# Splitting the first attention weight into high and low parts during the last key/value tile, with the final four tiles unrolled on the Scalar and Vector engines

A Trainium2 kernel in raw Bass, reviewed for correctness before it was run.

## The reference

~~~python
import numpy as np
import jax
import jax.numpy as jnp
def _softmax(x, axis=-1):
    return jax.nn.softmax(x, axis=axis)
def _gelu(x):
    return jax.nn.gelu(x, approximate=True)
def _silu(x):
    return jax.nn.silu(x)
def _sigmoid(x):
    return jax.nn.sigmoid(x)
def _layernorm(x, axis=-1, eps=1e-05):
    m = jnp.mean(x, axis=axis, keepdims=True)
    v = jnp.var(x, axis=axis, keepdims=True)
    return (x - m) / jnp.sqrt(v + eps)
def _scatter_add(tgt, idx, src, axis=0):
    return tgt.at[idx].add(src)
def _segment_sum(src, seg, n):
    return jax.ops.segment_sum(src, seg, n)
kernel_name = 'mk_flamingo_gated_d1_seqx_r8_923132'
def setup_inputs(seed: int=0):
    np.random.seed(seed)
    _w = jnp.asarray
    def _rec_inputs():
        import jax
        import jax.numpy as jnp
        _rk = jax.random.key(seed)
        x = -0.0002928 + 1 * jax.random.normal(jax.random.fold_in(_rk, 1), (32, 64, 512), jnp.float32)
        _lenS = 64 - jax.random.randint(jax.random.fold_in(_rk, 7), (32,), 0, max(1, 64 // 4) + 1, jnp.int32)
        _lenS2 = 64 - jax.random.randint(jax.random.fold_in(_rk, 8), (32,), 0, max(1, 64 // 4) + 1, jnp.int32)
        _ctx_4096P = jax.random.normal(jax.random.fold_in(_rk, 11), (32, 16, 512), jnp.float32)
        _ctx_4096c = jax.random.dirichlet(jax.random.fold_in(_rk, 511), 0.3 * jnp.ones((16,), jnp.float32), (32, 64))
        _ctx_4096t = jnp.einsum('bsk,bkd->bsd', _ctx_4096c, _ctx_4096P)
        _ctx_4096t = _ctx_4096t * jax.lax.rsqrt(jnp.mean(jnp.square(_ctx_4096t)) + 1e-12) * 0.953939
        ctx_4096 = -2.8382e-05 + 0.999851 * (_ctx_4096t + 0.3 * jax.random.normal(jax.random.fold_in(_rk, 611), (32, 64, 512), jnp.float32))
        _validS = jnp.arange(64)[None, :] < _lenS[:, None]
        _validS2 = jnp.arange(64)[None, :] < _lenS2[:, None]
        _causal = jnp.tril(jnp.ones((64, 64), dtype=bool))
        mask_1x1xSxS2_ff0 = jnp.where(jnp.ones((1, 1, 64, 64), dtype=bool), 0.0, -1000000000.0).astype(jnp.float32)
        _g = jax.random.normal(jax.random.fold_in(_rk, 9001), (2, 1), jnp.float32)
        _g = jnp.sign(_g) * jnp.maximum(jnp.abs(_g), 1.0) + (_g == 0) * 1.0
        g_xattn = _g[0]
        g_ffn = _g[1]
        return (x, ctx_4096, mask_1x1xSxS2_ff0, g_xattn, g_ffn)
    x, ctx_4096, mask_1x1xSxS2_ff0, g_xattn, g_ffn = _rec_inputs()
    def _L0_xattn_setup():
        import jax, jax.numpy as jnp
        import numpy as np
        B, Q, K, D = (1, 128, 6404, 512)
        H, KVH, HD = (32, 8, 128)
        GROUPS = H // KVH
        EPS = 1e-05
        def _rmsnorm(x, w):
            xf = x.astype(jnp.float32)
            var = jnp.mean(xf * xf, axis=-1, keepdims=True)
            return (xf * jax.lax.rsqrt(var + EPS)).astype(x.dtype) * w
        key = jax.random.key(seed)
        ks = jax.random.split(key, 8)
        s = 0.02
        return {'hidden_states': jax.random.normal(ks[0], (B, Q, D), jnp.float32), 'cross_attention_states': jax.random.normal(ks[1], (B, K, D), jnp.float32), 'attention_mask': jnp.zeros((B, 1, Q, K), jnp.float32), 'Wq': jax.random.normal(ks[2], (H * HD, D), jnp.float32) * s, 'Wk': jax.random.normal(ks[3], (KVH * HD, D), jnp.float32) * s, 'Wv': jax.random.normal(ks[4], (KVH * HD, D), jnp.float32) * s, 'Wo': jax.random.normal(ks[5], (D, H * HD), jnp.float32) * s, 'q_norm_w': jnp.ones((HD,), jnp.float32), 'k_norm_w': jnp.ones((HD,), jnp.float32)}
    _L0_xattn_all = _L0_xattn_setup()
    _L0_xattn_in = {k: v for k, v in _L0_xattn_all.items() if k in ('Wq', 'Wk', 'Wv', 'Wo', 'q_norm_w', 'k_norm_w')}
    del _L0_xattn_all
    def _L0_ffn_setup():
        import jax, jax.numpy as jnp
        import numpy as np
        HIDDEN = 512
        MOE_INTER = 128
        SHARED_INTER = 512
        NUM_EXPERTS = 16
        TOP_K = 2
        def _moe_forward(x, gate_w, w_gate_up, w_down, shared_w_gate_up, shared_w_down):
            orig_shape = x.shape
            x2 = x.reshape(-1, orig_shape[-1])
            gu_s = x2 @ shared_w_gate_up.T
            g_s, u_s = jnp.split(gu_s, 2, axis=-1)
            shared_out = jax.nn.silu(g_s) * u_s @ shared_w_down.T
            logits = x2 @ gate_w.T
            probs = jax.nn.softmax(logits, axis=-1)
            topk_vals, topk_idx = jax.lax.top_k(probs, TOP_K)
            topk_vals = topk_vals / jnp.sum(topk_vals, axis=-1, keepdims=True)
            combine = jnp.sum(jax.nn.one_hot(topk_idx, NUM_EXPERTS, dtype=x2.dtype) * topk_vals[..., None], axis=1)
            gu = jnp.einsum('th,eih->eti', x2, w_gate_up)
            g, u = jnp.split(gu, 2, axis=-1)
            act = jax.nn.silu(g) * u
            out_e = jnp.einsum('eti,ehi->eth', act, w_down)
            moe_out = jnp.einsum('eth,te->th', out_e, combine)
            return (moe_out + shared_out).reshape(orig_shape)
        key = jax.random.key(seed)
        ks = jax.random.split(key, 6)
        s = 0.02
        hidden_states = jax.random.normal(ks[0], (2, 256, HIDDEN), dtype=jnp.float32)
        gate_w = jax.random.normal(ks[1], (NUM_EXPERTS, HIDDEN), dtype=jnp.float32) * s
        w_gate_up = jax.random.normal(ks[2], (NUM_EXPERTS, 2 * MOE_INTER, HIDDEN), dtype=jnp.float32) * s
        w_down = jax.random.normal(ks[3], (NUM_EXPERTS, HIDDEN, MOE_INTER), dtype=jnp.float32) * s
        shared_w_gate_up = jax.random.normal(ks[4], (2 * SHARED_INTER, HIDDEN), dtype=jnp.float32) * s
        shared_w_down = jax.random.normal(ks[5], (HIDDEN, SHARED_INTER), dtype=jnp.float32) * s
        return {'hidden_states': hidden_states, 'gate_w': gate_w, 'w_gate_up': w_gate_up, 'w_down': w_down, 'shared_w_gate_up': shared_w_gate_up, 'shared_w_down': shared_w_down}
    _L0_ffn_all = _L0_ffn_setup()
    _L0_ffn_in = {k: v for k, v in _L0_ffn_all.items() if k in ('gate_w', 'w_gate_up', 'w_down', 'shared_w_gate_up', 'shared_w_down')}
    del _L0_ffn_all
    return {'x': x, 'ctx_4096': ctx_4096, 'mask_1x1xSxS2_ff0': mask_1x1xSxS2_ff0, 'g_xattn': g_xattn, 'g_ffn': g_ffn, 'L0_xattn_Wq': _L0_xattn_in['Wq'], 'L0_xattn_Wk': _L0_xattn_in['Wk'], 'L0_xattn_Wv': _L0_xattn_in['Wv'], 'L0_xattn_Wo': _L0_xattn_in['Wo'], 'L0_xattn_q_norm_w': _L0_xattn_in['q_norm_w'], 'L0_xattn_k_norm_w': _L0_xattn_in['k_norm_w'], 'L0_ffn_gate_w': _L0_ffn_in['gate_w'], 'L0_ffn_w_gate_up': _L0_ffn_in['w_gate_up'], 'L0_ffn_w_down': _L0_ffn_in['w_down'], 'L0_ffn_shared_w_gate_up': _L0_ffn_in['shared_w_gate_up'], 'L0_ffn_shared_w_down': _L0_ffn_in['shared_w_down']}
def reference(x, ctx_4096, mask_1x1xSxS2_ff0, g_xattn, g_ffn, L0_xattn_Wq, L0_xattn_Wk, L0_xattn_Wv, L0_xattn_Wo, L0_xattn_q_norm_w, L0_xattn_k_norm_w, L0_ffn_gate_w, L0_ffn_w_gate_up, L0_ffn_w_down, L0_ffn_shared_w_gate_up, L0_ffn_shared_w_down):
    import jax
    import jax.numpy as jnp
    def _L0_xattn_ref(hidden_states, cross_attention_states, attention_mask, Wq, Wk, Wv, Wo, q_norm_w, k_norm_w):
        import jax, jax.numpy as jnp
        import numpy as np
        B, Q, K, D = (1, 128, 6404, 512)
        H, KVH, HD = (32, 8, 128)
        GROUPS = H // KVH
        EPS = 1e-05
        def _rmsnorm(x, w):
            xf = x.astype(jnp.float32)
            var = jnp.mean(xf * xf, axis=-1, keepdims=True)
            return (xf * jax.lax.rsqrt(var + EPS)).astype(x.dtype) * w
        bsz, q_len, _ = hidden_states.shape
        kv_len = cross_attention_states.shape[1]
        q = (hidden_states @ Wq.T).reshape(bsz, q_len, H, HD).transpose(0, 2, 1, 3)
        k = (cross_attention_states @ Wk.T).reshape(bsz, kv_len, KVH, HD).transpose(0, 2, 1, 3)
        v = (cross_attention_states @ Wv.T).reshape(bsz, kv_len, KVH, HD).transpose(0, 2, 1, 3)
        q = _rmsnorm(q, q_norm_w)
        k = jnp.repeat(k, GROUPS, axis=1)
        v = jnp.repeat(v, GROUPS, axis=1)
        k = _rmsnorm(k, k_norm_w)
        scale = 1.0 / np.sqrt(HD)
        scores = jnp.einsum('bhqd,bhkd->bhqk', q, k) * scale
        scores = scores + attention_mask[:, :, :, :kv_len]
        probs = jax.nn.softmax(scores.astype(jnp.float32), axis=-1).astype(q.dtype)
        out = jnp.einsum('bhqk,bhkd->bhqd', probs, v)
        out = out.transpose(0, 2, 1, 3).reshape(bsz, q_len, H * HD)
        return out @ Wo.T
    def _L0_ffn_ref(hidden_states, gate_w, w_gate_up, w_down, shared_w_gate_up, shared_w_down):
        import jax, jax.numpy as jnp
        import numpy as np
        HIDDEN = 512
        MOE_INTER = 128
        SHARED_INTER = 512
        NUM_EXPERTS = 16
        TOP_K = 2
        def _moe_forward(x, gate_w, w_gate_up, w_down, shared_w_gate_up, shared_w_down):
            orig_shape = x.shape
            x2 = x.reshape(-1, orig_shape[-1])
            gu_s = x2 @ shared_w_gate_up.T
            g_s, u_s = jnp.split(gu_s, 2, axis=-1)
            shared_out = jax.nn.silu(g_s) * u_s @ shared_w_down.T
            logits = x2 @ gate_w.T
            probs = jax.nn.softmax(logits, axis=-1)
            topk_vals, topk_idx = jax.lax.top_k(probs, TOP_K)
            topk_vals = topk_vals / jnp.sum(topk_vals, axis=-1, keepdims=True)
            combine = jnp.sum(jax.nn.one_hot(topk_idx, NUM_EXPERTS, dtype=x2.dtype) * topk_vals[..., None], axis=1)
            gu = jnp.einsum('th,eih->eti', x2, w_gate_up)
            g, u = jnp.split(gu, 2, axis=-1)
            act = jax.nn.silu(g) * u
            out_e = jnp.einsum('eti,ehi->eth', act, w_down)
            moe_out = jnp.einsum('eth,te->th', out_e, combine)
            return (moe_out + shared_out).reshape(orig_shape)
        return _moe_forward(hidden_states, gate_w, w_gate_up, w_down, shared_w_gate_up, shared_w_down)
    x = x + jnp.tanh(g_xattn[0]) * _L0_xattn_ref(_layernorm(x, axis=-1), ctx_4096, mask_1x1xSxS2_ff0, L0_xattn_Wq, L0_xattn_Wk, L0_xattn_Wv, L0_xattn_Wo, L0_xattn_q_norm_w, L0_xattn_k_norm_w)
    x = x + jnp.tanh(g_ffn[0]) * _L0_ffn_ref(_layernorm(x, axis=-1), L0_ffn_gate_w, L0_ffn_w_gate_up, L0_ffn_w_down, L0_ffn_shared_w_gate_up, L0_ffn_shared_w_down)
    return x
_drawn_inputs = setup_inputs
def setup_inputs(seed=0):
    import zlib
    import numpy as np
    out = dict(_drawn_inputs(seed))
    spreads = {'L0_xattn_q_norm_w': (1.0, 0.6), 'L0_xattn_k_norm_w': (1.0, 0.6)}
    factors = {'L0_ffn_gate_w': 3.747, 'L0_ffn_w_gate_up': 3.513, 'L0_ffn_w_down': 3.511}
    for name, (base, spread) in spreads.items():
        noise = np.random.default_rng([zlib.crc32(name.encode()), seed]).standard_normal(out[name].shape)
        drawn = base * np.exp(spread * noise) if base else spread * noise
        out[name] = jnp.asarray(drawn.astype(out[name].dtype))
    for name, factor in factors.items():
        out[name] = (out[name] * factor).astype(out[name].dtype)
    return out
~~~

## The kernel before

This version passed the check below.

Parts that the change does not touch are left out, as marked.

~~~python
from contextlib import ExitStack
import numpy as np
import concourse.bass as bass
from concourse import mybir
F32 = mybir.dt.float32
F32R = mybir.dt.float32r
BF16 = mybir.dt.bfloat16
I32 = mybir.dt.int32
U32 = mybir.dt.uint32
ALU = mybir.AluOpType
ACT = mybir.ActivationFunctionType
AX = mybir.AxisListType.X
P = 128
B, S, D = 32, 64, 512
T = B * S
KD = D // P
H, KVH, HD = 32, 8, 128
HG = H // KVH
NT = T // P
CT = 2 * P
NC = T // CT
CB = CT // S
STEPS = KVH * NC
E, EI = 16, 128
SI = 512
NB = (2 * T + E * (P - 1)) // P + 1
NBX = NB + 2
EPS = 1e-5
KV_PIECES = ((0, 1024), (1024, 2048), (2048, 4096), (4096, 6144), (6144, 8192))
def build(nc, x, ctxT, wk, wv, w_att, w_shd, mask, g_x, g_f, q_w, k_w, gate, w_gu, w_dn, out):
    kbuf = nc.dram_tensor("kbuf", [STEPS, P, CT], F32, kind="Internal").ap()
    vbuf = nc.dram_tensor("vbuf", [STEPS, P, CT], F32, kind="Internal").ap()
    h2buf = nc.dram_tensor("h2buf", [T, D], F32, kind="Internal").ap()
    ybuf = nc.dram_tensor("ybuf", [NB * P, D], F32, kind="Internal").ap()
    slotbuf = nc.dram_tensor("slotbuf", [NB * P, 1], I32, kind="Internal").ap()
# ... lines 36 to 39 left out
    with ExitStack() as ctx:
        def sb(name, shape, dt=F32, stack=ctx):
            return stack.enter_context(nc.sbuf_tensor(name, shape, dt))
        def sem(name):
            return ctx.enter_context(nc.semaphore(name))
# ... lines 45 to 65 left out
        with ExitStack() as a:
            W = [[sb(f"w{p}{'hl'[q]}", [P, 4096], F32R, a) for q in range(2)] for p in range(2)]
# ... lines 68 to 151 left out
        PS = [ctx.enter_context(nc.psum_tensor(f"ps{q}", [P, 512], F32)) for q in range(8)]
# ... lines 153 to 200 left out
        def _(sp):
# ... lines 202 to 235 left out
            sp.wait_ge(k_stored, 16 * NT + 16)
            sp.wait_ge(w_hi, 8)
            sp.wait_ge(w_lo, 8)
            sp.dma_start(kt[:].rearrange("p b t -> p (b t)"), kbuf[0]).then_inc(kt_in, 16)
            sp.dma_start(vt[:].rearrange("p b t -> p (b t)"), vbuf[0]).then_inc(vt_in, 16)
            sp.dma_start(graw[:], gate).then_inc(g_in, 16)
            def next_loads(i, x_tiles=None):
                sp.wait_ge(s_done, i + 1)
                sp.dma_start(kt[:].rearrange("p b t -> p (b t)"), kbuf[i + 1]).then_inc(kt_in, 16)
                sp.wait_ge(v_split, 2 * i + 2)
                sp.dma_start(vt[:].rearrange("p b t -> p (b t)"), vbuf[i + 1]).then_inc(vt_in, 16)
                if x_tiles is not None:
                    x_tiles()
                sp.wait_ge(w_hi, i + 8)
                sp.wait_ge(w_lo, i + 8)
                sp.dma_start(wraw[:], w_att[i + NC]).then_inc(wr_in, 16)
            with sp.Fori(0, STEPS - NC) as i:
# ... lines 253 to 257 left out
            with sp.Fori(0, NC - 3) as t:
# ... lines 259 to 262 left out
                next_loads(t + STEPS - NC + 2, x_tiles)
            sp.wait_ge(w_hi, STEPS + 7)
            sp.wait_ge(w_lo, STEPS + 7)
            sp.dma_start(wraw[:], w_att[STEPS - 1 + NC]).then_inc(wr_in, 16)
            sp.wait_ge(pT_done, STEPS)
# ... lines 268 to 284 left out
            def load_gate_up(c):
                sp.wait_ge(gu_done, 8 * c + 8)
                sp.dma_start(wgu[:, bass.ds(4 * c, 4), :],
                             w_gu[bass.ds(4 * c, 4)].rearrange("e p n -> p e n")).then_inc(wgu_in, 16)
            with sp.Fori(0, 3) as c:
                load_gate_up(c)
# ... lines 291 to 305 left out
        def _(pool):
# ... lines 307 to 325 left out
            with pool.Fori(0, NT) as n:
                pool.wait_ge(ln_var, n + 1)
                pool.tensor_tensor(rs1[:], ve1[:], mhalf[:, 0:1], ALU.pow).then_inc(ln_rt, 1)
                pool.wait_ge(k_var, n + 1)
                pool.tensor_tensor(kr[:], kv_[:], mhalf[:, 0:KVH], ALU.pow).then_inc(k_rt, 1)
            pool.wait_ge(kvw_lo, len(KV_PIECES))
            pool.memset(accf[:, 4096:8192], 0.0).then_inc(acc_zero, 1)
            pool.wait_ge(w_hi, 8)
            pool.wait_ge(w_lo, 8)
            pool.wait_ge(v_stored, 16 * NT + 16)
            pool.wait_ge(k_stored, 16 * NT + 16)
            pool.memset(onec[:], 1.0).then_inc(acc_zero, 1)
            for t in (ah, al):
                pool.memset(t[:, 1].rearrange("p h b s -> p (h b s)").bitcast(F32), 0.0).then_inc(acc_zero, 1)
            pool.memset(accf[:, 0:4096], 0.0).then_inc(acc_zero, 1)
            def split_squares(j):
                flat = lambda t: t.rearrange("p b h s -> p (b h s)")
                part = [flat(sqb[:, z, 0]) for z in range(3)]
                pool.wait_ge(q_sq, 2 * j + 1)
                pool.wait_ge(sq_b1, 2 * j + 1)
                pool.tensor_tensor(flat(sq[:, 0]), flat(sq[:, 0]), part[0], ALU.subtract).then_inc(sq_pool, 1)
                pool.wait_ge(sq_pool, 3 * j + 1)
                pool.sem_inc(pool_mark, 1)
                pool.tensor_copy(part[1], flat(sq[:, 0])).then_inc(sq_pool, 1)
                pool.wait_ge(sq_pool, 3 * j + 2)
                pool.tensor_tensor(part[2], flat(sq[:, 0]), part[1], ALU.subtract).then_inc(sq_pool, 1)
            def inverse_root(j):
                pool.wait_ge(q_var, j + 1)
                pool.tensor_tensor(qr[:], qv[:], mhalf[:, 0:8], ALU.pow).then_inc(q_rt, 1)
            with pool.Fori(0, STEPS) as j:
# ... lines 356 to 361 left out
                pool.wait_ge(v_split, 2 * j + 1)
                pool.tensor_tensor(vhl[1][:], vt[:], vhl[0][:], ALU.subtract).then_inc(v_split, 1)
            for z in range(2):
                ts = slice(z * 8, z * 8 + 8)
                pool.wait_ge(var3, z + 1)
                pool.tensor_tensor(rs3[:, ts], ve3[:, ts], mhalf[:, 0:8], ALU.pow).then_inc(rt3, 1)
            pool.wait_ge(shd_hi, 1)
            pool.wait_ge(o_done, 2 * STEPS + 1)
            pool.tensor_tensor(W[1][0][:, 2048:4096], draw[:], W[1][0][:, 0:2048], ALU.subtract).then_inc(shd_lo, 1)
            pool.wait_ge(slot_ok, 1)
            pool.wait_ge(zero_st, 16)
            for s in range(2):
                for n in range(NT):
                    pool.indirect_dma_start(slotbuf, bass.IndirectOffsetOnAxis(sli[:, s, n:n + 1], 0),
                                            tok[:, n:n + 1], None).then_inc(scat, 16)
            pool.wait_ge(sidx_ok, 1)
            for q in range(4):
                pool.wait_ge(h2_stored[q], 16 * (NT // 4) + 16)
            with pool.Fori(0, NBX // 2) as m:
                for q in range(2):
                    b = 2 * m + q
                    pool.wait_ge(xgT_done, b + 1)
                    pool.tensor_copy(icur[q][:], sidx[:, bass.ds(b, 1)]).then_inc(ic_ok, 1)
                    pool.wait_ge(ic_ok, b + 1)
                    pool.sem_inc(pool_mark, 1)
                    pool.indirect_dma_start(xg[q][:], None, h2buf,
                                            bass.IndirectOffsetOnAxis(icur[q][:, 0:1], 0)).then_inc(xg_in[q], 16)
            pool.wait_ge(y_st[0], 16 * (NB // 2) + 16)
            pool.wait_ge(y_st[1], 16 * (NB // 2) + 16)
            for n in range(NT):
                if n >= 4:
                    pool.wait_ge(add2, n - 3)
                for s, (y, y_in) in enumerate(((y1, y1_in), (y2, y2_in))):
                    pool.indirect_dma_start(y[n % 4][:], None, ybuf,
                                            bass.IndirectOffsetOnAxis(sli[:, s, n:n + 1], 0)).then_inc(y_in[n % 4], 16)
        def pv_view(bp, b2):
            return PS[4 + b2][:, bp * 256:(bp + 1) * 256].rearrange("p (h s) -> p h s", s=S)
# ... lines 399 to 403 left out
        def _(pe):
# ... lines 405 to 407 left out
            pe.sem_inc(pv_done, 2)
            def kv_half(j, cp, tt):
                for k in range(KD):
                    if j == 0 and k % 2 == 0:
# ... lines 412 to 417 left out
            with pe.Fori(0, NC // 2) as m:
                for cp in range(2):
                    for tt in range(2):
                        c = 2 * m + cp
                        n = 4 * m + 2 * cp + tt
                        if tt == 0:
                            pe.wait_ge(ctx_hi, c + 1)
                            pe.wait_ge(ctx_lo, c + 1)
                        for j in range(2):
                            if j == 1:
                                pe.wait_ge(kvw_lo, 3)
                            pe.wait_ge(kn_done, 2 * n + 1 + j)
                            kv_half(j, cp, tt).then_inc(k_done, 1)
                        for j in range(2):
                            pe.wait_ge(kvw_lo, j + 4)
                            pe.wait_ge(v_evac, 2 * n + 1 + j)
                            kv_half(2 + j, cp, tt).then_inc(v_done, 1)
                        pe.wait_ge(h_done, n + 1)
                        for k in range(KD):
                            mm = pe.transpose(PS[6][:, k * P:(k + 1) * P], h1[:, k * P:(k + 1) * P], ident[:])
                        mm.then_inc(hT_done, 1)
                        for j in range(2):
                            pe.wait_ge(kn_done, 2 * n + 3 + j)
                            pe.wait_ge(kT_evac, 2 * n + 1 + j)
                            for q in range(4):
                                mm = pe.transpose(PS[4 + j][:, q * P:(q + 1) * P], kn[:, 4 * j + q, :], ident[:])
                            mm.then_inc(kT_done, 1)
            def q_head(hp, h, chunk, w):
                for k in range(KD):
# ... lines 447 to 501 left out
            def step(i, chunk_q, w_q, w_o, w_before, q_ready, o_ready):
                if q_ready is not None:
                    pe.wait_ge(w_lo, q_ready)
                pe.wait_ge(sq_b1, 2 * i + 1)
                q_head(0, 0, chunk_q, w_q)
# ... lines 507 to 516 left out
                project_out(1, w_before, (3,))
                pe.wait_ge(w_lo, o_ready)
                pe.wait_ge(a_hi, 4 * i + 6)
                pe.wait_ge(a_lo, 4 * i + 6)
                pe.wait_ge(acc_done, 2 * i + 2)
                project_out(0, w_o, (0, 1, 2, 3))
            pe.wait_ge(w_lo, 4)
            for hp in range(2):
                q_head(hp, 0, 0, W[0])
# ... lines 526 to 528 left out
            q_sums(0)
            def group(i0, p, last=False):
                step(i0, 1, W[p], W[p], W[1 - p], None, i0 + 8)
                with pe.Fori(0, NC - 2) as t:
# ... lines 533 to 645 left out
            def expert_gate_up(b, q, e, ks):
# ... lines 647 to 650 left out
                if ks[-1] == KD - 1:
                    mm.then_inc(eg_done, 1)
            def expert_of(b, early=False):
                e = pe.value_load(ebi[0:1, bass.ds(b, 1)], min_val=0, max_val=E - 1)
                if early:
# ... lines 656 to 663 left out
                          start=True, stop=True).then_inc(ed_done, 1)
            gate_up(3, 3, (0,))
            pe.wait_ge(act_f, 17)
            expert_T(0, 0)
            expert_T(1, 1)
            gate_up(3, 3, (1,))
            pe.wait_ge(wdn_in, 16)
            pe.wait_ge(wgu_in, 48)
            pe.wait_ge(act_f, 18)
            e0 = expert_of(0, early=True)
            pe.wait_ge(xgT_evac, 1)
            expert_gate_up(0, 0, e0, range(KD))
            def expert_step(b, q, early=False):
                expert_T(b + 2, q)
                e = expert_of(b + 1, early)
                pe.wait_ge(xgT_evac, b + 2)
                expert_gate_up(b + 1, 1 - q, e, (0, 1))
                pe.wait_ge(e_act, b + 1)
                pe.transpose(PS[4][:, 0:P], acte[:], ident[:]).then_inc(eT_done, 1)
                expert_gate_up(b + 1, 1 - q, e, (2, 3))
                expert_down(b, q)
            for b in range(2):
                expert_step(b, b, early=True)
            pe.wait_ge(wgu_in, 64)
            with pe.Fori(1, NB // 2) as m:
                for q in range(2):
                    expert_step(2 * m + q, q)
            pe.wait_ge(ye_ok, NB + 2)
            pe.wait_ge(eT_evac, NB)
            pe.wait_ge(sidx_ok, 1)
            for it in range(4):
                down(3, it)
        @block.scalar
        def _(act):
            act.sem_inc(v_evac, 2)
            act.sem_inc(kT_evac, 2)
            act.sem_inc(a_hi, 4)
            act.wait_ge(ctx_in, 16)
            act.copy(c_hi[0][:], craw[:]).then_inc(ctx_hi, 1)
            for z, (c0, c1) in enumerate(KV_PIECES):
                act.wait_ge(kvw_in[z], 16)
                act.copy(W[c0 // 4096][0][:, c0 % 4096:c0 % 4096 + c1 - c0], accf[:, c0:c1]).then_inc(kvw_hi, 1)
            act.wait_ge(setup_in, 96)
            act.activation(tg[:], gcol[:], ACT.Tanh).then_inc(const_act, 1)
            act.wait_ge(const_dve, 1)
            with act.Fori(0, NC // 2) as m:
                for cp in range(2):
                    for tt in range(2):
                        c = 2 * m + cp
                        n = 4 * m + 2 * cp + tt
                        if tt == 1:
                            act.wait_ge(ctx_in, 16 * c + 32)
                            act.copy(c_hi[1 - cp][:], craw[:]).then_inc(ctx_hi, 1)
                        for j in range(2):
                            act.wait_ge(k_done, 2 * n + 1 + j)
                            act.activation(ksq[:, j].rearrange("p g d -> p (g d)"), PS[j][:],
                                           ACT.Square).then_inc(k_sq, 1)
                        act.wait_ge(v_stored, 16 * n + 16)
                        for j in range(2):
                            act.wait_ge(v_done, 2 * n + 1 + j)
                            act.copy(vo[:, j * 512:(j + 1) * 512], PS[2 + j][:]).then_inc(v_evac, 1)
                        act.wait_ge(hT_done, n + 1)
                        act.copy(hT[:, bass.ds(c, 1), 0, :, tt * P:(tt + 1) * P].rearrange("p a k t -> p (a k) t"),
                                 PS[6][:].rearrange("p (k t) -> p k t", k=KD)).then_inc(hT_hi, 1)
                        act.wait_ge(k_stored, 16 * n + 16)
                        for j in range(2):
                            act.wait_ge(kT_done, 2 * n + 1 + j)
                            act.activation(ko[:, 4 * j:4 * j + 4, :].rearrange("p g t -> p (g t)"), PS[4 + j][:],
                                           ACT.Copy, scale=wqk[:, 0:1]).then_inc(kT_evac, 1)
            act.wait_ge(w0_in, 16)
            for s in range(8):
                act.copy(W[0][0][:, s * 512:(s + 1) * 512], accf[:, s * 512:(s + 1) * 512]).then_inc(w_hi, 1)
            act.wait_ge(v_stored, 16 * NT + 16)
            act.wait_ge(k_stored, 16 * NT + 16)
            act.wait_ge(w_lo, 8)
            act.wait_ge(g_in, 16)
            act.wait_ge(const_dve, 2)
            act.copy(g_hl[:, :, 0:E], graw[:].rearrange("p (k e) -> p k e", k=KD)).then_inc(g_hi_ok, 1)
            q_view = lambda hp: PS[hp][:].rearrange("p (h b s) -> p b h s", h=2, b=CB)
            def q_out(hp, j):
                act.wait_ge(q_done, 2 * j + 1 + hp)
                act.copy(qs[:, hp], q_view(hp)).then_inc(q_copy, 1)
            def squares(hp, j):
                act.wait_ge(ss_done, j + 1)
                act.activation(sq[:, hp], q_view(hp), ACT.Square).then_inc(q_sq, 1)
                act.activation(sqb[:, 0, hp], q_view(hp), ACT.Square).then_inc(sq_b1, 1)
            def squares_2(j):
                act.wait_ge(sq_r, j + 1)
                act.copy(sqb[:, 1, 1], sq[:, 1]).then_inc(sq_b2, 1)
            def exps(j):
                for hp in range(2):
                    act.wait_ge(s_sub, 2 * j + 1 + hp)
                    act.activation(pb[:, CB * hp:CB * hp + CB, :], pb[:, CB * hp:CB * hp + CB, :], ACT.Exp).then_inc(
                        s_exp, 1)
            for hp in range(2):
                q_out(hp, 0)
                squares(hp, 0)
            squares_2(0)
            exps(0)
            def probs_hi(i):
                act.wait_ge(pT_done, i + 1)
                for bp in range(2):
                    act.copy(pt[0][:, bp, :], PS[2 + bp][:, 0:HG * S]).then_inc(pT_hi, 1)
            def a_hi_tile(i, bp):
                if bp == 1:
                    act.wait_ge(o_done, 2 * i + 1)
                    act.wait_ge(a_lo, 4 * i + 6)
                for b2 in range(2):
                    act.wait_ge(pv_done, 2 * i + 3 + b2)
                    act.copy(ah[:, bp, :, b2, :], pv_view(bp, b2)).then_inc(a_hi, 1)
            def split_slice(i, w, sl):
                act.wait_ge(wr_in, 16 * i + 16)
                act.copy(w[0][:, bass.ds(sl * 512, 512)] if not isinstance(sl, int) else
                         w[0][:, sl * 512:(sl + 1) * 512], wraw[:]).then_inc(w_hi, 1)
            def act_step(i, w, sl):
                act.wait_ge(s_done, i + 1)
                q_out(0, i + 1)
# ... lines 781 to 802 left out
            act.wait_ge(shd_in, 16)
            act.copy(W[1][0][:, 0:2048], draw[:]).then_inc(shd_hi, 1)
            for n in range(NT):
                act.wait_ge(h2T_done, n + 1)
                act.copy(hT[:, n // 2, 0, :, (n % 2) * P:(n % 2 + 1) * P],
                         PS[n % 4][:].rearrange("p (k t) -> p k t", k=KD)).then_inc(h2T_hi, 1)
                if n + 4 < NT:
# ... lines 810 to 812 left out
                    act.activation(h2[n % 4][:], acc[:, n + 4, :], ACT.Identity, bias=nb3[:, n + 4:n + 5],
                                   scale=rs3[:, n + 4:n + 5]).then_inc(h2_act, 1)
            for c in range(4):
                act.wait_ge(lg_done, c + 1)
                act.copy(lgT[:, c * 512:(c + 1) * 512], PS[4 + c][0:E, :]).then_inc(lg_evac, 1)
                act.copy(lgT2[:, c * 512:(c + 1) * 512], PS[4 + c][2 * E:3 * E, :]).then_inc(lg_evac, 1)
            def silu_split(c, first=False):
                for it in range(4):
                    act.wait_ge(gu_done, 8 * c + 2 * it + 1)
                    act.wait_ge(act_f, 4 * c + it + 2)
                    act.activation(sgt[0][:], PS[2 * (it % 2)][:], ACT.Silu).then_inc(sil, 1)
                    if first and it == 0:
                        act.wait_ge(rt_sub, 1)
                        act.activation(rb[:], ra[:], ACT.Exp).then_inc(rt_exp, 1)
                    act.wait_ge(act_f, 4 * c + it + 3)
                    act.copy(W[1][1][:, it * 512:(it + 1) * 512], aft[0][:]).then_inc(act_hi, 1)
            silu_split(0, first=True)
            with act.Fori(1, 4) as c:
                silu_split(c)
            def xT_out(b, q):
                act.wait_ge(xgT_done, b + 3)
                act.copy(xgT[q][:].rearrange("p k t -> p (k t)"), PS[q][:]).then_inc(xgT_evac, 1)
            def silu(b, q):
                act.wait_ge(eg_done, b + 1)
                act.activation(sge[:], PS[2 + q][:, 0:EI], ACT.Silu).then_inc(e_sil, 1)
            act.wait_ge(gu_done, 32)
            xT_out(0, 0)
            xT_out(1, 1)
            silu(0, 0)
            with act.Fori(0, NB // 2) as m:
                for q in range(2):
                    b = 2 * m + q
                    act.wait_ge(eg_done, b + 1)
                    xT_out(b + 2, q)
                    act.wait_ge(e_act, b + 1)
                    silu(b + 1, 1 - q)
        @block.vector
        def _(dve):
            dve.sem_inc(kn_done, 2)
            dve.sem_inc(a_lo, 4)
            dve.sem_inc(acc_done, 2)
            dve.sem_inc(act_f, 2)
            dve.sem_inc(sh_done, 4)
            dve.sem_inc(ye_ok, 2)
            dve.wait_ge(ctx_hi, 1)
            dve.tensor_tensor(c_lo[0][:], craw[:], c_hi[0][:], ALU.subtract).then_inc(ctx_lo, 1)
            for z, (c0, c1) in enumerate(KV_PIECES):
                dve.wait_ge(kvw_hi, z + 1)
                cs = slice(c0 % 4096, c0 % 4096 + c1 - c0)
                dve.tensor_tensor(W[c0 // 4096][1][:, cs], accf[:, c0:c1], W[c0 // 4096][0][:, cs],
                                  ALU.subtract).then_inc(kvw_lo, 1)
            dve.wait_ge(setup_in, 96)
            dve.tensor_tensor(wqk[:], qkw[:, 0:1], qkw[:, 1:2], ALU.mult).then_inc(const_dve, 1)
            with dve.Fori(0, NC // 2) as m:
                for cp in range(2):
                    for tt in range(2):
                        c = 2 * m + cp
                        n = 4 * m + 2 * cp + tt
                        dve.wait_ge(x_in, 16 * n + 16)
                        dve.bn_stats(st1[:], xt[tt][:]).then_inc(ln_st, 1)
                        dve.wait_ge(ln_st, n + 1)
                        dve.sem_inc(dve_mark, 1)
                        dve.bn_aggr(mv1[:], st1[:]).then_inc(ln_mv, 1)
                        dve.wait_ge(ln_mv, n + 1)
                        dve.tensor_scalar(ve1[:], mv1[:, 1:2], EPS, None, ALU.add).then_inc(ln_var, 1)
                        if tt == 1:
                            dve.wait_ge(ctx_hi, c + 2)
                            dve.tensor_tensor(c_lo[1 - cp][:], craw[:], c_hi[1 - cp][:],
                                              ALU.subtract).then_inc(ctx_lo, 1)
                        dve.wait_ge(ln_rt, n + 1)
                        dve.tensor_scalar(h1[:], xt[tt][:], mv1[:, 0:1], rs1[:, 0:1], ALU.subtract,
                                          ALU.mult).then_inc(h_done, 1)
                        dve.wait_ge(k_sq, 2 * n + 2)
                        dve.tensor_reduce(kss[:], ksq[:].rearrange("p j g d -> p (j g) d"), AX,
                                          ALU.add).then_inc(k_ss, 1)
                        dve.wait_ge(k_ss, n + 1)
                        dve.tensor_scalar(kv_[:], kss[:], 1.0 / HD, EPS, ALU.mult, ALU.add).then_inc(k_var, 1)
                        dve.wait_ge(k_rt, n + 1)
                        for j in range(2):
                            dve.tensor_tensor(kn[:, 4 * j:4 * j + 4, :],
                                              PS[j][:].rearrange("p (g d) -> p g d", d=HD),
                                              kr[:, 4 * j:4 * j + 4].unsqueeze(2).to_broadcast([P, 4, HD]),
                                              ALU.mult).then_inc(kn_done, 1)
                        dve.wait_ge(hT_hi, n + 1)
                        ts = slice(tt * P, (tt + 1) * P)
                        dve.tensor_tensor(hT[:, bass.ds(c, 1), 1, :, ts].rearrange("p a k t -> p (a k) t"),
                                          PS[6][:].rearrange("p (k t) -> p k t", k=KD),
                                          hT[:, bass.ds(c, 1), 0, :, ts].rearrange("p a k t -> p (a k) t"),
                                          ALU.subtract).then_inc(hT_lo, 1)
            for s in range(8):
                dve.wait_ge(w_hi, s + 1)
                cs = slice(s * 512, (s + 1) * 512)
                dve.tensor_tensor(W[0][1][:, cs], accf[:, cs], W[0][0][:, cs], ALU.subtract).then_inc(w_lo, 1)
            def squares_rest(j):
                dve.wait_ge(sq_b1, 2 * j + 2)
                dve.wait_ge(q_sq, 2 * j + 2)
                dve.tensor_tensor(sq[:, 1], sq[:, 1], sqb[:, 0, 1], ALU.subtract).then_inc(sq_r, 1)
            def squares_last(j):
                dve.wait_ge(sq_r, j + 1)
                dve.wait_ge(sq_b2, j + 1)
                dve.tensor_tensor(sqb[:, 2, 1], sq[:, 1], sqb[:, 1, 1], ALU.subtract).then_inc(sq_b3, 1)
            def add_out(count, bp, tile):
                dve.wait_ge(o_done, count)
                dst = accf[:, bass.ds(tile * D, D)] if not isinstance(tile, int) else \
                    accf[:, tile * D:(tile + 1) * D]
                dve.tensor_tensor(dst, PS[6 + bp][:], dst, ALU.add).then_inc(acc_done, 1)
            def a_rest(i, bp):
                for b2 in range(2):
                    dve.wait_ge(a_hi, 4 * i + 5 + 2 * bp + b2)
                    dve.tensor_tensor(al[:, bp, :, b2, :], pv_view(bp, b2), ah[:, bp, :, b2, :],
                                      ALU.subtract).then_inc(a_lo, 1)
            def softmax(j, *meanwhile):
                per_row = lambda t: t[:].unsqueeze(2).to_broadcast([P, 8, S])
                dve.wait_ge(ss_done, j + 2)
                dve.tensor_scalar(qv[:], PS[2][:, 0:8], HD * EPS, None, ALU.add).then_inc(q_var, 1)
                half = lambda t, hp: t[:, CB * hp:CB * hp + CB, :]
                half_row = lambda t, hp: t[:, CB * hp:CB * hp + CB].unsqueeze(2).to_broadcast([P, CB, S])
                if meanwhile:
                    meanwhile[0]()
                dve.wait_ge(q_rt, j + 1)
                dve.wait_ge(s_done, j + 1)
                dve.tensor_tensor(pb[:], PS[3][:].rearrange("p (b s) -> p b s", s=S), per_row(qr),
                                  ALU.mult).then_inc(s_scaled, 1)
                dve.wait_ge(s_scaled, j + 1)
                dve.tensor_tensor(pb[:], pb[:], maskb[:].unsqueeze(1).to_broadcast([P, 8, S]),
                                  ALU.add).then_inc(s_masked, 1)
                dve.wait_ge(s_masked, j + 1)
                dve.tensor_reduce(mx[:], pb[:], AX, ALU.max).then_inc(s_max, 1)
                dve.wait_ge(s_max, j + 1)
                for hp in range(2):
                    dve.tensor_tensor(half(pb, hp), half(pb, hp), half_row(mx, hp), ALU.subtract).then_inc(s_sub, 1)
                if meanwhile:
                    meanwhile[1]()
                dve.wait_ge(s_exp, 2 * j + 2)
                dve.tensor_reduce(sm[:], pb[:], AX, ALU.add).then_inc(s_sum, 1)
                dve.wait_ge(s_sum, j + 1)
                dve.reciprocal(rc[:], sm[:]).then_inc(s_rcp, 1)
                dve.wait_ge(s_rcp, j + 1)
                for hp in range(2):
                    dve.tensor_tensor(half(pb, hp), half(pb, hp), half_row(rc, hp), ALU.mult).then_inc(p_ready, 1)
            def probs_lo(i):
                for bp in range(2):
                    dve.wait_ge(pT_hi, 2 * i + 1 + bp)
                    dve.tensor_tensor(pt[1][:, bp, :], PS[2 + bp][:, 0:HG * S], pt[0][:, bp, :],
                                      ALU.subtract).then_inc(pT_evac, 1)
            def slice_lo(i, w, sl):
                dve.wait_ge(w_hi, i + 9)
                ws = bass.ds(sl * 512, 512) if not isinstance(sl, int) else slice(sl * 512, (sl + 1) * 512)
                dve.tensor_tensor(w[1][:, ws], wraw[:], w[0][:, ws], ALU.subtract).then_inc(w_lo, 1)
            def residual(n, b):
                row = acc[:, n, :] if isinstance(n, int) else acc[:, bass.ds(n, 1), :].rearrange("p a d -> p (a d)")
                st = st3[:, n, :] if isinstance(n, int) else st3[:, bass.ds(n, 1), :].rearrange("p a d -> p (a d)")
                dve.wait_ge(x3_in[b], 8 * (n - b) + 16)
                dve.scalar_tensor_tensor(out=row, in0=row, scalar=tg[:, 0:1], in1=xt3[b][:],
                                         op0=ALU.mult, op1=ALU.add).then_inc(x1_done, 1)
                dve.wait_ge(x1_done, n + 1)
                dve.bn_stats(st, row).then_inc(st_done, 1)
            def dve_step(i, w, sl, tile, tile_before, complete=(None, None)):
                probs_lo(i)
                if complete[0] is not None:
# ... lines 973 to 982 left out
                slice_lo(i, w, sl)
            dve.wait_ge(v_stored, 16 * NT + 16)
            dve.wait_ge(k_stored, 16 * NT + 16)
            dve.wait_ge(pool_const, 10)
            dve.tensor_copy(trib[:], tri[:]).then_inc(tri_ok, 1)
# ... lines 988 to 990 left out
            dve.tensor_tensor(g_hl[:, :, 2 * E:3 * E], graw[:].rearrange("p (k e) -> p k e", k=KD), g_hl[:, :, 0:E],
                              ALU.subtract).then_inc(g_lo_ok, 1)
            dve.wait_ge(acc_zero, 5)
            squares_rest(0)
# ... lines 995 to 1011 left out
            def statistics(z):
                for n in range(8 * z, 8 * z + 8):
                    dve.wait_ge(st_done, n + 1)
                    dve.bn_aggr(mv3[:, n, :], st3[:, n, :]).then_inc(mv_done, 1)
                dve.wait_ge(mv_done, 8 * z + 8)
                dve.tensor_scalar(ve3[:, 8 * z:8 * z + 8], mv3[:, 8 * z:8 * z + 8, 1], EPS, None,
                                  ALU.add).then_inc(var3, 1)
            def normalise(n):
                dve.wait_ge(rt3, n // 8 + 1)
                dve.tensor_scalar(h2[n % 4][:], acc[:, n, :], mv3[:, n, 0:1], rs3[:, n:n + 1], ALU.subtract,
                                  ALU.mult).then_inc(h2_done, 1)
            def shift(z):
                ts = slice(8 * z, 8 * z + 8)
                dve.wait_ge(rt3, z + 1)
                dve.scalar_tensor_tensor(out=nb3[:, ts], in0=mv3[:, ts, 0], scalar=-1.0, in1=rs3[:, ts],
                                         op0=ALU.mult, op1=ALU.mult).then_inc(nb_ok, 1)
            def h2T_rest(n):
                dve.wait_ge(h2T_hi, n + 1)
                part = [hT[:, n // 2, x_, :, (n % 2) * P:(n % 2 + 1) * P] for x_ in range(2)]
                dve.tensor_tensor(part[1], PS[n % 4][:].rearrange("p (k t) -> p k t", k=KD), part[0],
                                  ALU.subtract).then_inc(h2T_lo, 1)
            i = STEPS - 1
            add_out(2 * i + 1, 1, 13)
# ... lines 1035 to 1059 left out
            def shared_in(c, it):
                dve.wait_ge(sil, 4 * c + it + 1)
                dve.wait_ge(gu_done, 8 * c + 2 * it + 2)
                if not (isinstance(c, int) and c == 0 and it == 0):
                    dve.wait_ge(act_lo, 4 * c + it)
                dve.tensor_tensor(aft[0][:], PS[2 * (it % 2) + 1][:], sgt[0][:], ALU.mult).then_inc(act_f, 1)
                dve.wait_ge(act_f, 4 * c + it + 3)
                dve.wait_ge(act_hi, 4 * c + it + 1)
                dve.tensor_tensor(W[1][1][:, 2048 + it * 512:2048 + (it + 1) * 512], aft[0][:],
                                  W[1][1][:, it * 512:(it + 1) * 512], ALU.subtract).then_inc(act_lo, 1)
            def shared_out(c):
                for tl in range(4):
# ... lines 1072 to 1074 left out
                    dve.scalar_tensor_tensor(out=dst, in0=PS[4 + tl][:], scalar=tg[:, 1:2], in1=dst,
                                             op0=ALU.mult, op1=ALU.add).then_inc(sh_done, 1)
            def shared(c):
                for it in range(4):
# ... lines 1079 to 1092 left out
            link(dve.tensor_reduce(rsm[:], ra[:], AX, ALU.max))
            dve.tensor_tensor(ra[:], ra[:], over_e(rsm[:]), ALU.subtract).then_inc(rt_sub, 1)
            dve.wait_ge(rt_exp, 1)
            link(dve.tensor_reduce(rsm[:], rb[:], AX, ALU.add))
# ... lines 1097 to 1110 left out
            for s, oh in enumerate((oh1, oh2)):
                link(dve.tensor_copy(slf[:, s, :], i8[:, :, s]))
                link(dve.tensor_tensor(oh[:], over_n(iota_e[:]), over_e(slf[:, s, :]), ALU.is_equal))
            dve.tensor_tensor(rab[:], oh1[:], oh2[:], ALU.add).then_inc(rank_in, 1)
            shared_in(0, 1)
            dve.wait_ge(rank_done, 1)
            dve.tensor_copy(ra[:].rearrange("p n e -> p (n e)"), PS[5][:, 0:NT * E]).then_inc(rank_out, 1)
            dve.tensor_scalar(stb[:], PS[6][:, 0:E], 1.0 / P, None, ALU.mult).then_inc(rank_out, 1)
            shared_in(0, 2)
            dve.wait_ge(rank_out, 2)
# ... lines 1121 to 1150 left out
            def gated(b, q):
                dve.wait_ge(e_sil, b + 1)
                dve.tensor_tensor(acte[:], PS[2 + q][:, EI:2 * EI], sge[:], ALU.mult).then_inc(e_act, 1)
            gated(0, 0)
            with dve.Fori(0, NB // 2) as m:
# ... lines 1156 to 1163 left out
            def combine(m):
                for q in range(4):
# ... lines 1166 to 1170 left out
                    dve.scalar_tensor_tensor(out=row, in0=y1[q][:], scalar=w[0], in1=row,
                                             op0=ALU.mult, op1=ALU.add).then_inc(add1, 1)
                    dve.wait_ge(add1, n + 1)
                    dve.wait_ge(y2_in[q], 16 * m + 16)
                    dve.scalar_tensor_tensor(out=row, in0=y2[q][:], scalar=w[1], in1=row,
                                             op0=ALU.mult, op1=ALU.add).then_inc(add2, 1)
            combine(0)
            shared_out(3)
# ... lines 1179 to 1181 left out
def kernel(**inputs):
# ... lines 1183 to 1213 left out
    aps = {k: nc.dram_tensor(f"in_{k}", v.shape, mybir.dt.from_np(v.dtype), kind="ExternalInput").ap()
           for k, v in arrays.items()}
    out = nc.dram_tensor("out_0", (NT, P, D), F32, kind="ExternalOutput").ap()
# ... lines 1217 to 1220 left out
~~~

## The change

The first attention weight must be split into a high part in `W[0][0]` and a low part in `W[0][1]` before the query projection can start, and this used to happen only after the whole key/value loop. The change does slices 0–3, which the first query heads need, inside the last tile, once the last key projection has released `W[0]`. The loop body becomes a function `kv_tile` on both engines; three trips stay in `Fori` and tiles 12–15 are unrolled so that the last can carry the extra work. Slices 4–7 still follow the loop, so TensorE can start `q_head` sooner.

~~~diff
--- before.py
+++ after.py
@@ -705,35 +705,42 @@
                 act.copy(W[c0 // 4096][0][:, c0 % 4096:c0 % 4096 + c1 - c0], accf[:, c0:c1]).then_inc(kvw_hi, 1)
             act.wait_ge(setup_in, 96)
             act.activation(tg[:], gcol[:], ACT.Tanh).then_inc(const_act, 1)
             act.wait_ge(const_dve, 1)
-            with act.Fori(0, NC // 2) as m:
+            def split_first(slices):
+                for z in slices:
+                    act.copy(W[0][0][:, z * 512:(z + 1) * 512], accf[:, z * 512:(z + 1) * 512]).then_inc(w_hi, 1)
+            def kv_tile(c, n, cp, tt, n_last=False):
+                if tt == 1:
+                    act.wait_ge(ctx_in, 16 * c + 32)
+                    act.copy(c_hi[1 - cp][:], craw[:]).then_inc(ctx_hi, 1)
+                for j in range(2):
+                    act.wait_ge(k_done, 2 * n + 1 + j)
+                    act.activation(ksq[:, j].rearrange("p g d -> p (g d)"), PS[j][:],
+                                   ACT.Square).then_inc(k_sq, 1)
+                if n_last:
+                    act.wait_ge(w0_in, 16)
+                    act.wait_ge(k_done, 2 * NT)
+                    split_first(range(0, 4))
+                act.wait_ge(v_stored, 16 * n + 16)
+                for j in range(2):
+                    act.wait_ge(v_done, 2 * n + 1 + j)
+                    act.copy(vo[:, j * 512:(j + 1) * 512], PS[2 + j][:]).then_inc(v_evac, 1)
+                act.wait_ge(hT_done, n + 1)
+                act.copy(hT[:, bass.ds(c, 1), 0, :, tt * P:(tt + 1) * P].rearrange("p a k t -> p (a k) t"),
+                         PS[6][:].rearrange("p (k t) -> p k t", k=KD)).then_inc(hT_hi, 1)
+                act.wait_ge(k_stored, 16 * n + 16)
+                for j in range(2):
+                    act.wait_ge(kT_done, 2 * n + 1 + j)
+                    act.activation(ko[:, 4 * j:4 * j + 4, :].rearrange("p g t -> p (g t)"), PS[4 + j][:],
+                                   ACT.Copy, scale=wqk[:, 0:1]).then_inc(kT_evac, 1)
+            with act.Fori(0, NC // 2 - 1) as m:
                 for cp in range(2):
                     for tt in range(2):
-                        c = 2 * m + cp
-                        n = 4 * m + 2 * cp + tt
-                        if tt == 1:
-                            act.wait_ge(ctx_in, 16 * c + 32)
-                            act.copy(c_hi[1 - cp][:], craw[:]).then_inc(ctx_hi, 1)
-                        for j in range(2):
-                            act.wait_ge(k_done, 2 * n + 1 + j)
-                            act.activation(ksq[:, j].rearrange("p g d -> p (g d)"), PS[j][:],
-                                           ACT.Square).then_inc(k_sq, 1)
-                        act.wait_ge(v_stored, 16 * n + 16)
-                        for j in range(2):
-                            act.wait_ge(v_done, 2 * n + 1 + j)
-                            act.copy(vo[:, j * 512:(j + 1) * 512], PS[2 + j][:]).then_inc(v_evac, 1)
-                        act.wait_ge(hT_done, n + 1)
-                        act.copy(hT[:, bass.ds(c, 1), 0, :, tt * P:(tt + 1) * P].rearrange("p a k t -> p (a k) t"),
-                                 PS[6][:].rearrange("p (k t) -> p k t", k=KD)).then_inc(hT_hi, 1)
-                        act.wait_ge(k_stored, 16 * n + 16)
-                        for j in range(2):
-                            act.wait_ge(kT_done, 2 * n + 1 + j)
-                            act.activation(ko[:, 4 * j:4 * j + 4, :].rearrange("p g t -> p (g t)"), PS[4 + j][:],
-                                           ACT.Copy, scale=wqk[:, 0:1]).then_inc(kT_evac, 1)
-            act.wait_ge(w0_in, 16)
-            for s in range(8):
-                act.copy(W[0][0][:, s * 512:(s + 1) * 512], accf[:, s * 512:(s + 1) * 512]).then_inc(w_hi, 1)
+                        kv_tile(2 * m + cp, 4 * m + 2 * cp + tt, cp, tt)
+            for n in range(NT - 4, NT):
+                kv_tile(n // 2, n, n // 2 % 2, n % 2, n_last=(n == NT - 1))
+            split_first(range(4, 8))
             act.wait_ge(v_stored, 16 * NT + 16)
             act.wait_ge(k_stored, 16 * NT + 16)
             act.wait_ge(w_lo, 8)
             act.wait_ge(g_in, 16)
@@ -862,48 +869,54 @@
                 dve.tensor_tensor(W[c0 // 4096][1][:, cs], accf[:, c0:c1], W[c0 // 4096][0][:, cs],
                                   ALU.subtract).then_inc(kvw_lo, 1)
             dve.wait_ge(setup_in, 96)
             dve.tensor_tensor(wqk[:], qkw[:, 0:1], qkw[:, 1:2], ALU.mult).then_inc(const_dve, 1)
-            with dve.Fori(0, NC // 2) as m:
+            def rest_first(slices):
+                for z in slices:
+                    dve.wait_ge(w_hi, z + 1)
+                    cs = slice(z * 512, (z + 1) * 512)
+                    dve.tensor_tensor(W[0][1][:, cs], accf[:, cs], W[0][0][:, cs], ALU.subtract).then_inc(w_lo, 1)
+            def kv_tile(c, n, cp, tt, n_last=False):
+                dve.wait_ge(x_in, 16 * n + 16)
+                dve.bn_stats(st1[:], xt[tt][:]).then_inc(ln_st, 1)
+                dve.wait_ge(ln_st, n + 1)
+                dve.sem_inc(dve_mark, 1)
+                dve.bn_aggr(mv1[:], st1[:]).then_inc(ln_mv, 1)
+                dve.wait_ge(ln_mv, n + 1)
+                dve.tensor_scalar(ve1[:], mv1[:, 1:2], EPS, None, ALU.add).then_inc(ln_var, 1)
+                if tt == 1:
+                    dve.wait_ge(ctx_hi, c + 2)
+                    dve.tensor_tensor(c_lo[1 - cp][:], craw[:], c_hi[1 - cp][:],
+                                      ALU.subtract).then_inc(ctx_lo, 1)
+                dve.wait_ge(ln_rt, n + 1)
+                dve.tensor_scalar(h1[:], xt[tt][:], mv1[:, 0:1], rs1[:, 0:1], ALU.subtract,
+                                  ALU.mult).then_inc(h_done, 1)
+                dve.wait_ge(k_sq, 2 * n + 2)
+                dve.tensor_reduce(kss[:], ksq[:].rearrange("p j g d -> p (j g) d"), AX,
+                                  ALU.add).then_inc(k_ss, 1)
+                dve.wait_ge(k_ss, n + 1)
+                dve.tensor_scalar(kv_[:], kss[:], 1.0 / HD, EPS, ALU.mult, ALU.add).then_inc(k_var, 1)
+                dve.wait_ge(k_rt, n + 1)
+                for j in range(2):
+                    dve.tensor_tensor(kn[:, 4 * j:4 * j + 4, :],
+                                      PS[j][:].rearrange("p (g d) -> p g d", d=HD),
+                                      kr[:, 4 * j:4 * j + 4].unsqueeze(2).to_broadcast([P, 4, HD]),
+                                      ALU.mult).then_inc(kn_done, 1)
+                if n_last:
+                    rest_first(range(0, 4))
+                dve.wait_ge(hT_hi, n + 1)
+                ts = slice(tt * P, (tt + 1) * P)
+                dve.tensor_tensor(hT[:, bass.ds(c, 1), 1, :, ts].rearrange("p a k t -> p (a k) t"),
+                                  PS[6][:].rearrange("p (k t) -> p k t", k=KD),
+                                  hT[:, bass.ds(c, 1), 0, :, ts].rearrange("p a k t -> p (a k) t"),
+                                  ALU.subtract).then_inc(hT_lo, 1)
+            with dve.Fori(0, NC // 2 - 1) as m:
                 for cp in range(2):
                     for tt in range(2):
-                        c = 2 * m + cp
-                        n = 4 * m + 2 * cp + tt
-                        dve.wait_ge(x_in, 16 * n + 16)
-                        dve.bn_stats(st1[:], xt[tt][:]).then_inc(ln_st, 1)
-                        dve.wait_ge(ln_st, n + 1)
-                        dve.sem_inc(dve_mark, 1)
-                        dve.bn_aggr(mv1[:], st1[:]).then_inc(ln_mv, 1)
-                        dve.wait_ge(ln_mv, n + 1)
-                        dve.tensor_scalar(ve1[:], mv1[:, 1:2], EPS, None, ALU.add).then_inc(ln_var, 1)
-                        if tt == 1:
-                            dve.wait_ge(ctx_hi, c + 2)
-                            dve.tensor_tensor(c_lo[1 - cp][:], craw[:], c_hi[1 - cp][:],
-                                              ALU.subtract).then_inc(ctx_lo, 1)
-                        dve.wait_ge(ln_rt, n + 1)
-                        dve.tensor_scalar(h1[:], xt[tt][:], mv1[:, 0:1], rs1[:, 0:1], ALU.subtract,
-                                          ALU.mult).then_inc(h_done, 1)
-                        dve.wait_ge(k_sq, 2 * n + 2)
-                        dve.tensor_reduce(kss[:], ksq[:].rearrange("p j g d -> p (j g) d"), AX,
-                                          ALU.add).then_inc(k_ss, 1)
-                        dve.wait_ge(k_ss, n + 1)
-                        dve.tensor_scalar(kv_[:], kss[:], 1.0 / HD, EPS, ALU.mult, ALU.add).then_inc(k_var, 1)
-                        dve.wait_ge(k_rt, n + 1)
-                        for j in range(2):
-                            dve.tensor_tensor(kn[:, 4 * j:4 * j + 4, :],
-                                              PS[j][:].rearrange("p (g d) -> p g d", d=HD),
-                                              kr[:, 4 * j:4 * j + 4].unsqueeze(2).to_broadcast([P, 4, HD]),
-                                              ALU.mult).then_inc(kn_done, 1)
-                        dve.wait_ge(hT_hi, n + 1)
-                        ts = slice(tt * P, (tt + 1) * P)
-                        dve.tensor_tensor(hT[:, bass.ds(c, 1), 1, :, ts].rearrange("p a k t -> p (a k) t"),
-                                          PS[6][:].rearrange("p (k t) -> p k t", k=KD),
-                                          hT[:, bass.ds(c, 1), 0, :, ts].rearrange("p a k t -> p (a k) t"),
-                                          ALU.subtract).then_inc(hT_lo, 1)
-            for s in range(8):
-                dve.wait_ge(w_hi, s + 1)
-                cs = slice(s * 512, (s + 1) * 512)
-                dve.tensor_tensor(W[0][1][:, cs], accf[:, cs], W[0][0][:, cs], ALU.subtract).then_inc(w_lo, 1)
+                        kv_tile(2 * m + cp, 4 * m + 2 * cp + tt, cp, tt)
+            for n in range(NT - 4, NT):
+                kv_tile(n // 2, n, n // 2 % 2, n % 2, n_last=(n == NT - 1))
+            rest_first(range(4, 8))
             def squares_rest(j):
                 dve.wait_ge(sq_b1, 2 * j + 2)
                 dve.wait_ge(q_sq, 2 * j + 2)
                 dve.tensor_tensor(sq[:, 1], sq[:, 1], sqb[:, 0, 1], ALU.subtract).then_inc(sq_r, 1)
~~~

## The check

The check is the build for the chip, then a run in the instruction-level simulator with its race detector on. The run must end, and the outputs must be finite and agree with the reference within bounds. The ways it can end:

A. it passes
B. a data race: two accesses to the same memory (SBUF, PSUM or DRAM) that nothing orders, a PSUM bank conflict among them
C. a semaphore race: a wait that different increments can meet, or an increment or clear that is not ordered with a wait and can change what the wait sees
D. deadlock or hang: instructions wait on each other for ever, whether the build finds the cycle, the simulator stops, or the run times out
E. NaN or inf turns up in an output or on the way
F. wrong values: finite, but they differ from the reference by more than the check allows
G. a read of memory that was never written or still holds another tile's data, or an access out of bounds
H. the build refuses the kernel: no space, an operand or instruction that the hardware rules do not allow, or a check of the builder such as low-precision accumulation
I. the chip stops the program with an error

## The review, before the run

**Overwriting `W[0]` early.** `KV_PIECES` puts columns 0–4095 in `W[0]` and 4096–8191 in `W[1]`. The `kvw_lo` waits show that `kv_half` 0 and 1 use the first three pieces and halves 2 and 3 the last two. Keys therefore read `W[0]` and values read `W[1]`.

Each tile raises `k_done` twice, so `act.wait_ge(k_done, 2 * NT)` is met at 32, after the last key matmul. The value matmuls still in flight do not read `W[0]`. The Vector engine's write of `W[0][1]` follows `w_hi`, so it inherits the same order.

**Weaker meaning of `pe.wait_ge(w_lo, 4)`.** Before the change, this also implied that both engines had finished the loop. Now it does not, so each thing TensorE touches next needs another order.
- PS[0] and PS[1], written by `q_head`: the Scalar squares come before `split_first`. The Vector `kn` multiplies come before `rest_first`, and TensorE also waits on `kn_done`. Safe.
- `hT` for chunk 0: tiles 0 and 1 were finished by the Vector engine long before `w_lo` reaches 4. Tile 15's late `hT` writes are in chunk 7. Safe.
- PS[2] and PS[3], possibly still being copied to `vo`: `q_sums(0)` needs squares that Scalar makes only after its last tile. Scores need `qs` and `kt`; `kt` is loaded after `k_stored` reaches `16 * NT + 16`. Three TensorE lines here are not shown, but these data dependencies hold.
- PS[4] to PS[6]: the attention uses of these banks come after softmax, `a_hi` or `w_lo` 8, all later than the last evacuation.

**Semaphore counts.** `w_hi` and `w_lo` still get 4 + 4 increments, each from one engine in slice order. `rest_first` waits for z + 1, that is 1–4 and then 5–8. The value 8 still arrives after each engine's last tile, so the `w_hi`/`w_lo` 8 waits on SP and Pool, and Scalar's `w_lo` 8 wait, keep their old meaning for the reuse of `accf` and phase buffers.

**Trips.** NC is 8 and NT is 16. Three `Fori` trips cover n = 0–11 and the unrolled part covers 12–15. `n // 2` gives c = 6, 6, 7, 7; `n // 2 % 2` gives cp = 0, 0, 1, 1; `n % 2` gives tt. The last `ctx_in` wait is 144 and the last `ctx_hi` wait is 9, as before.

**Static index.** `bass.ds(c, 1)` now receives a Python integer. `expert_of(0, early=True)` already does this through `bass.ds(b, 1)`, so the build should accept it.

**Deadlock.** In the last tile Vector waits on Scalar for `w_hi` 1–4. Scalar has already issued its squares and needs nothing more from Vector to reach those copies. Its later wait on `hT_done` needs `h_done`, which Vector raised earlier in the tile.

**Least trust: `act.wait_ge(w0_in, 16)`.** It now stands before the last `v_evac` and `kT_evac`. If SP issued the first weight load only after its last stores, SP would wait for those evacuations while Scalar waited for the load. The SP lines are not shown. The destination `accf[:, 0:4096]` is free after the third key/value piece is split, so an early load is natural and the move only makes sense with one.

**Numerics and memory.** Operations, operands and slices are unchanged. Vector and Scalar read `accf` after `w0_in`, directly or through `w_hi`. The Pool memset of `accf[:, 0:4096]` still waits for `w_lo` 8. No new uninitialised read appears.

Chances: A 84%, B 5%, C 1%, D 6%, E 0.5%, F 1%, G 0.5%, H 1.5%, I 0.5%.

Forecast: A.

## The result

The version passed the check.

## Which parts matter

Each of these was run through the same check:

- the change without its part at lines 709 to 735 (from `with act.Fori(0, NC // 2) as m:`) of the kernel before: passed the check
- the change without its part at lines 866 to 905 (from `with dve.Fori(0, NC // 2) as m:`) of the kernel before: passed the check

## Why

The change moves half of a weight split ahead of the end of the key/value loop. The moved writes, and the earlier signal they raise, needed other guards; each has one.

**Overwriting `W[0]`.** Half 1 (keys) waits for `kvw_lo` 3, and halves 2 and 3 (values) for 4 and 5; the wait of half 0 is in lines left out. By `KV_PIECES` this points to the key weights in `W[0]` and the value weights in `W[1]`.

TensorE raises `k_done` twice per tile, 32 times in all. At n = 15 the loop's own wait `act.wait_ge(k_done, 2 * n + 1 + j)` reaches 32 at j = 1, so `act.wait_ge(k_done, 2 * NT)` repeats an order already held. The increment sits on the instruction that `kv_half` returns, taken here to be the last matmul of the half, since those lines are left out. The Trainium skill ("TensorE: Matmul & The Clock Gate") says matmuls complete in program order, so the earlier readers are finished too. Vector's write to `W[0][1]` inherits this through `dve.wait_ge(w_hi, z + 1)`.

With `n_last` set one tile earlier, the squares would show only that `k_done` had reached 30. The extra wait for 32 would then still protect the weights; without it, Scalar could overwrite `W[0]` while tile 15 still needs it (not run).

**The weaker `pe.wait_ge(w_lo, 4)`.** The value 4 no longer implies that both engines have left the loop.
- PS[0] and PS[1]: TensorE's last transposes wait for `kn_done` 33 and 34. The counter starts at 2 and gains 32, so all readers of the key banks are done before `q_head`.
- PS[2] and PS[3]: Scalar makes the first query squares only after `act.wait_ge(v_stored, 16 * NT + 16)`. The sums need those squares, and the scores need `kt`, loaded after the matching `k_stored` wait.
- Value 8: slices 4–7 follow the last tile on both engines, so waits for `w_hi` or `w_lo` 8 keep their old meaning.

**No cycle on Vector's new wait.** In code order within tile 15, Vector raises `h_done`, then `kn_done`, then waits in `rest_first`. Scalar does its squares, then `split_first`, then waits for `hT_done`. Scalar's copies need nothing that follows Vector's wait.

The run without the Scalar part is stricter: Scalar then raises `w_hi` only after its whole loop. It still passes, because everything Scalar and TensorE need to finish tile 15 is raised before `rest_first`. In that mixed version, putting `rest_first` ahead of `h1` would close a cycle. Vector would wait for `w_hi`; Scalar would be at `hT_done`; TensorE would be at `h_done`, which Vector raises later (not run).

**The early `w0_in` wait.** The run without the Vector part keeps Scalar's early wait and early writes, and it passes. So does the full version. The weight load therefore does not depend on tile 15's later evacuations in a way that closes a cycle. The SP lines that issue it are left out, so their exact order is not visible.

**Numbers.** Three `Fori` trips cover n = 0–11, and the unrolled tiles cover 12–15 with c = 6, 6, 7, 7 and cp = 0, 0, 1, 1. The operations and operands are unchanged.

Neither part is needed for the other to pass. The runs do not show whether time was saved. They also do not separate the PS[2] and PS[3] ordering from TensorE lines that are left out. Of the three versions, only the full one allows TensorE's release before Scalar's last copies into `vo`; the run without the Vector part also allows it before the last copies into `ko`, since Vector's loop ends on `hT_hi`.

## On a chip

The Trainium skill ("PSUM — Partial Sum Buffer") says that two engines in the same bank and quadrant at once raise an error on the chip, while different banks run clean. By the code, TensorE may now fill PS[0] and PS[1] while Scalar and Vector still drain other banks, and semaphores rather than timing keep them apart. No chip run is shown, and whether the overlap saves time there is open.

## The review in hindsight

The forecast was right. The deciding step was to ask what `pe.wait_ge(w_lo, 4)` used to imply and to find a separate order for each bank and for `hT`. The split of `KV_PIECES` into key weights in `W[0]` and value weights in `W[1]` closed the other large risk.

Two arguments could have been firmer. For PS[2] and PS[3] the review relied, rightly, on squares coming "only after its last tile". The printed line `act.wait_ge(v_stored, 16 * NT + 16)` makes that order explicit, since the stores follow the copies into `vo`.

For `w0_in` it said "the move only makes sense with one", which argues from purpose and proves nothing about the order. It did mark the place as least trusted and kept 6% for a deadlock, which was fair with the SP lines left out.

It also did not say that the wait for `2 * NT` repeats the loop's own wait at n = 15. That has no effect on the result.

## What to carry to other kernels

When work is moved ahead of a loop's end, list everything its completion semaphore used to imply, and find another order for each buffer and bank the released engine touches next. Count the release of the old contents with real numbers: here `k_done` 32 frees `W[0]` while the value matmuls still use `W[1]`. For a wait moved into a loop body, check that everything the producer needs to reach its increment is raised before that wait; the run without the Scalar part shows that this holds here even with the increments left at their old, later place.
